# A change to a kernel

A Trainium2 kernel in Tile for eight cores. Each change is traced through the code before it is run; then its result is given, and at the end why.

## The reference

~~~python
import numpy as np
import jax
import jax.numpy as jnp
def _softmax(x, axis=-1):
    return jax.nn.softmax(x, axis=axis)
def _gelu(x):
    return jax.nn.gelu(x, approximate=True)
def _silu(x):
    return jax.nn.silu(x)
def _sigmoid(x):
    return jax.nn.sigmoid(x)
def _layernorm(x, axis=-1, eps=1e-05):
    m = jnp.mean(x, axis=axis, keepdims=True)
    v = jnp.var(x, axis=axis, keepdims=True)
    return (x - m) / jnp.sqrt(v + eps)
def _scatter_add(tgt, idx, src, axis=0):
    return tgt.at[idx].add(src)
def _segment_sum(src, seg, n):
    return jax.ops.segment_sum(src, seg, n)
kernel_name = 'mk_flamingo_gated_d1_seqx_r2_99710b'
def setup_float32(seed: int=0):
    np.random.seed(seed)
    _w = jnp.asarray
    def _rec_inputs():
        import jax
        import jax.numpy as jnp
        _rk = jax.random.key(0)
        x = -0.000125 + 0.9999 * jax.random.normal(jax.random.fold_in(_rk, 1), (4, 2048, 512), jnp.float32)
        _lenS = 2048 - jax.random.randint(jax.random.fold_in(_rk, 7), (4,), 0, max(1, 2048 // 4) + 1, jnp.int32)
        _lenS2 = 77 - jax.random.randint(jax.random.fold_in(_rk, 8), (4,), 0, max(1, 77 // 4) + 1, jnp.int32)
        _ctx_1024P = jax.random.normal(jax.random.fold_in(_rk, 11), (4, 16, 512), jnp.float32)
        _ctx_1024c = jax.random.dirichlet(jax.random.fold_in(_rk, 511), 0.3 * jnp.ones((16,), jnp.float32), (4, 77))
        _ctx_1024t = jnp.einsum('bsk,bkd->bsd', _ctx_1024c, _ctx_1024P)
        _ctx_1024t = _ctx_1024t * jax.lax.rsqrt(jnp.mean(jnp.square(_ctx_1024t)) + 1e-12) * 0.953939
        ctx_1024 = 4.13588e-05 + 0.999923 * (_ctx_1024t + 0.3 * jax.random.normal(jax.random.fold_in(_rk, 611), (4, 77, 512), jnp.float32))
        _g = jax.random.normal(jax.random.fold_in(_rk, 9001), (2, 1), jnp.float32)
        _g = jnp.sign(_g) * jnp.maximum(jnp.abs(_g), 1.0) + (_g == 0) * 1.0
        g_xattn = _g[0]
        g_ffn = _g[1]
        return (x, ctx_1024, g_xattn, g_ffn)
    x, ctx_1024, g_xattn, g_ffn = _rec_inputs()
    def _L0_xattn_setup():
        import jax, jax.numpy as jnp
        import numpy as np
        key = jax.random.key(0)
        k1, k2 = jax.random.split(key)
        hidden_states = jax.random.normal(k1, (8, 2048, 512), dtype=jnp.float32)
        visual_hidden_state = jax.random.normal(k2, (8, 512, 512), dtype=jnp.float32)
        return {'hidden_states': hidden_states, 'visual_hidden_state': visual_hidden_state}
    _L0_xattn_all = _L0_xattn_setup()
    _L0_xattn_in = {k: v for k, v in _L0_xattn_all.items() if k in ()}
    del _L0_xattn_all
    def _L0_ffn_setup():
        import jax, jax.numpy as jnp
        import numpy as np
        ALPHA = 1.0
        key = jax.random.key(0)
        ks = jax.random.split(key, 7)
        B, S, IN, OUT = (8, 4096, 512, 512)
        RANK, DDIM, UDIM = (4, 100, 50)
        return {'hidden_states': jax.random.normal(ks[0], (B, S, IN), dtype=jnp.float32), 'W': jax.random.normal(ks[1], (OUT, IN), dtype=jnp.float32) * 0.02, 'b': jax.random.normal(ks[2], (OUT,), dtype=jnp.float32) * 0.02, 'lora_down': jax.random.normal(ks[3], (RANK, DDIM), dtype=jnp.float32) * 0.1, 'lora_up': jax.random.normal(ks[4], (UDIM, RANK), dtype=jnp.float32) * 0.1, 'down_aux': jax.random.normal(ks[5], (DDIM, IN), dtype=jnp.float32) * 0.03, 'up_aux': jax.random.normal(ks[6], (OUT, UDIM), dtype=jnp.float32) * 0.03}
    _L0_ffn_all = _L0_ffn_setup()
    _L0_ffn_in = {k: v for k, v in _L0_ffn_all.items() if k in ('W', 'b', 'lora_down', 'lora_up', 'down_aux', 'up_aux')}
    del _L0_ffn_all
    return {'x': x, 'ctx_1024': ctx_1024, 'g_xattn': g_xattn, 'g_ffn': g_ffn, 'L0_ffn_W': _L0_ffn_in['W'], 'L0_ffn_b': _L0_ffn_in['b'], 'L0_ffn_lora_down': _L0_ffn_in['lora_down'], 'L0_ffn_lora_up': _L0_ffn_in['lora_up'], 'L0_ffn_down_aux': _L0_ffn_in['down_aux'], 'L0_ffn_up_aux': _L0_ffn_in['up_aux']}
def reference_float32(x, ctx_1024, g_xattn, g_ffn, L0_ffn_W, L0_ffn_b, L0_ffn_lora_down, L0_ffn_lora_up, L0_ffn_down_aux, L0_ffn_up_aux):
    import jax
    import jax.numpy as jnp
    def _L0_xattn_ref(hidden_states, visual_hidden_state):
        import jax, jax.numpy as jnp
        import numpy as np
        fusion_scores = jnp.einsum('bsd,bvd->bsv', hidden_states, visual_hidden_state)
        fusion_probs = jax.nn.softmax(fusion_scores, axis=-1)
        fusion_output = jnp.einsum('bsv,bvd->bsd', fusion_probs, visual_hidden_state)
        return fusion_output
    def _L0_ffn_ref(hidden_states, W, b, lora_down, lora_up, down_aux, up_aux):
        import jax, jax.numpy as jnp
        import numpy as np
        ALPHA = 1.0
        lilora_weight = up_aux @ (lora_up @ (lora_down @ down_aux))
        base = jnp.einsum('bsi,oi->bso', hidden_states, W) + b
        delta = jnp.einsum('bsi,oi->bso', hidden_states, lilora_weight)
        return base + ALPHA * delta
    x = x + jnp.tanh(g_xattn[0]) * _L0_xattn_ref(_layernorm(x, axis=-1), ctx_1024)
    x = x + jnp.tanh(g_ffn[0]) * _L0_ffn_ref(_layernorm(x, axis=-1), L0_ffn_W, L0_ffn_b, L0_ffn_lora_down, L0_ffn_lora_up, L0_ffn_down_aux, L0_ffn_up_aux)
    return x
_drawn_inputs = setup_float32
def setup_float32(seed=0):
    import zlib
    import numpy as np
    out = dict(_drawn_inputs(seed))
    spreads = {}
    factors = {'L0_ffn_b': 4.324,
     'L0_ffn_lora_down': 3.111,
     'L0_ffn_lora_up': 3.38,
     'L0_ffn_down_aux': 3.202,
     'L0_ffn_up_aux': 3.347}
    for name, (base, spread) in spreads.items():
        noise = np.random.default_rng([zlib.crc32(name.encode()), seed]).standard_normal(out[name].shape)
        drawn = base * np.exp(spread * noise) if base else spread * noise
        out[name] = jnp.asarray(drawn.astype(out[name].dtype))
    for name, factor in factors.items():
        out[name] = (out[name] * factor).astype(out[name].dtype)
    return out
def setup_inputs():
    return {k: jnp.asarray(v).astype(jnp.bfloat16) for k, v in setup_float32(0).items()}
def reference(**inputs):
    out = reference_float32(**{k: v.astype(jnp.float32) for k, v in inputs.items()})
    return jax.tree.map(lambda v: v.astype(jnp.bfloat16), out)
~~~

## The kernel

This version passes the check below.

~~~python
from concourse import bass, mybir
from concourse.libnrt import PhysicalAddress, get_dma_mask_from_physical, logical_to_physical_core_id
AF = mybir.ActivationFunctionType
ALU = mybir.AluOpType
BF = mybir.dt.bfloat16
F32 = mybir.dt.float32
ET = mybir.EngineType
R, T, P, D, V = 8, 8, 128, 512, 77
VE = V + 2
EPS = 1e-5
ARMS = 128
def input_shard_spec():
    return {
        "x": (("core_a", "core_b"), "hbm", None),
        "ctx_1024": (("core_a", "core_b"), None, None),
    }
def kernel(tc, ins, outs):
    nc = tc.nc
    with (
        tc.sbuf_pool(name="const", bufs=1) as cp,
        tc.sbuf_pool(name="work", bufs=3) as wp,
        tc.psum_pool(name="ps", bufs=1) as pp,
        tc.manual_schedule(engines={ET.PE, ET.DVE, ET.Activation, ET.SP, ET.Pool}),
        nc.allow_non_contiguous_dma(reason="50x4 factor read transposed"),
    ):
        body(nc, tc, cp, wp, pp, ins, outs)
class Planner:
    HOP = {ET.PE: 0.21, ET.Activation: 0.20, ET.DVE: 0.20, ET.Pool: 0.2}
    OWN = {ET.PE: 0.0, ET.Activation: 0.14, ET.DVE: 0.12, ET.Pool: 0.1}
    def __init__(self):
        self.ops, self.writer, self.readers = [], {}, {}
    def load(self, buf, at):
        self.ops.append(dict(eng=None, dur=0.0, fn=None, deps=set(), at=at, due=None))
        self.writer[buf] = len(self.ops) - 1
        self.readers[buf] = []
    def add(self, eng, dur, fn, r=(), w=(), due=None, at=0.0):
        i, deps = len(self.ops), set()
        for b in r:
            if b in self.writer:
                deps.add(self.writer[b])
        for b in w:
            if b in self.writer:
                deps.add(self.writer[b])
            deps.update(self.readers.get(b, ()))
        deps.discard(i)
        self.ops.append(dict(eng=eng, dur=dur, fn=fn, deps=deps, at=at, due=due))
        for b in r:
            self.readers.setdefault(b, []).append(i)
        for b in w:
            self.writer[b], self.readers[b] = i, []
    def hop(self, a, b):
        if a["eng"] is None:
            return 0.0
        return self.OWN[b["eng"]] if a["eng"] == b["eng"] else self.HOP[b["eng"]]
    def emit(self, filler):
        ops = self.ops
        for o in ops:
            o["late"] = 1e9 if o["due"] is None else o["due"]
        for i in reversed(range(len(ops))):
            for d in ops[i]["deps"]:
                ops[d]["late"] = min(ops[d]["late"], ops[i]["late"] - ops[i]["dur"] - self.hop(ops[d], ops[i]))
        todo = [i for i, o in enumerate(ops) if o["eng"] is not None]
        end = {i: o["at"] for i, o in enumerate(ops) if o["eng"] is None}
        free = {ET.PE: 0.7, ET.Activation: 2.2, ET.DVE: 0.9, ET.Pool: 0.0}
        order = []
        while todo:
            best = None
            for i in todo:
                o = ops[i]
                if any(d not in end for d in o["deps"]):
                    continue
                ready = max([o["at"]] + [end[d] + self.hop(ops[d], o) for d in o["deps"]])
                s = max(free[o["eng"]], ready)
                key = (round(s, 2), o["late"] - o["dur"])
                if best is None or key < best[0]:
                    best = (key, i, s)
            _, i, s = best
            o = ops[i]
            while o["eng"] == ET.PE and s < FILL_UNTIL and s - free[ET.PE] > FILL + 0.05:
                filler()
                free[ET.PE] += FILL
            dur = o["dur"]
            if o["eng"] == ET.PE:
                dur = dur * (2.0 if s < WARM_AT else 1.15)
            o["fn"]()
            end[i] = free[o["eng"]] = s + dur
            todo.remove(i)
        return end
FILL, FILL_UNTIL, WARM_AT = 0.214, 5.0, 5.0
def body(nc, tc, cp, wp, pp, ins, outs):
    x = ins["x"].rearrange("b s d -> (b s) d").rearrange("(p t) d -> p t d", p=P)
    ctx = ins["ctx_1024"].rearrange("b s d -> (b s) d")
    out = outs[0].rearrange("b s d -> (b s) d").rearrange("(r p t) d -> p r t d", r=R, p=P)
    W = ins["L0_ffn_W"].rearrange("(p c) i -> p c i", p=P)
    upa = ins["L0_ffn_up_aux"].rearrange("(p c) u -> p c u", p=P)
    def sb(shape, dt, name):
        return cp.tile(shape, dt, name=name)
    every = sb([P, T, R, D], BF, "every")
    x_sb = [sb([P, n, D], BF, f"x_sb{i}") for i, n in enumerate((1, 1, 2, 4))]
    y_sb = [sb([P, D], BF, f"y{t}") for t in range(T)]
    W_sb = [sb([P, 2, D], BF, f"w{c}") for c in range(2)]
    C = sb([VE, D], BF, "C")
    Cc = sb([V, D], BF, "Cc")
    ident = sb([P, P], BF, "ident")
    gx = sb([P, 2], BF, "gx")
    ld = sb([4, 100], BF, "ld")
    luT = sb([4, 50], BF, "luT")
    da = sb([100, D], BF, "da")
    ua = sb([P, 4, 50], BF, "ua")
    warm = sb([P, 256], BF, "warm")
    def xt(t):
        k, o = ((0, 0), (1, 0), (2, 0), (2, 1), (3, 0), (3, 1), (3, 2), (3, 3))[t]
        return x_sb[k][:, o]
    nc.sync.dma_start(out=x_sb[0][:], in_=x[:, 0:1])
    nc.scalar.dma_start(out=ld[:], in_=ins["L0_ffn_lora_down"][:, :])
    nc.sync.dma_start(out=Cc[:], in_=ctx)
    nc.scalar.dma_start(out=da[:], in_=ins["L0_ffn_down_aux"][:, :])
    nc.sync.dma_start(out=W_sb[0][:], in_=W[:, 0:2])
    nc.sync.dma_start(out=W_sb[1][:], in_=W[:, 2:4])
    nc.scalar.preload_act_table_set("natural_log_exp_and_others")
    nc.vector.memset(ident[:], 1.0)
    nc.vector.memset(warm[:], 0.0)
    nc.vector.memset(C[64:VE, :], 0.0)
    nc.sync.dma_start(out=C[0:V, :], in_=ctx)
    nc.sync.dma_start(out=C[V + 1 : V + 2, :], in_=ins["L0_ffn_b"][:].unsqueeze(0))
    nc.sync.dma_start(out=x_sb[1][:], in_=x[:, 1:2])
    nc.sync.dma_start(out=x_sb[2][:], in_=x[:, 2:4])
    nc.sync.dma_start(out=x_sb[3][:], in_=x[:, 4:8])
    nc.gpsimd.affine_select(out=ident[:], in_=ident[:], pattern=[[-1, P]], compare_op=ALU.is_equal,
                            fill=0.0, base=0, channel_multiplier=1)
    nc.gpsimd.dma_start(out=luT[:], in_=ins["L0_ffn_lora_up"][:, :].rearrange("u r -> r u"))
    nc.gpsimd.dma_start(out=gx[:, 0:1], in_=ins["g_xattn"][:].unsqueeze(0).to_broadcast([P, 1]))
    nc.gpsimd.dma_start(out=gx[:, 1:2], in_=ins["g_ffn"][:].unsqueeze(0).to_broadcast([P, 1]))
    nc.gpsimd.dma_start(out=ua[:], in_=upa)
    eps = sb([P, 1], F32, "eps")
    nc.vector.memset(eps[:], EPS)
    cT = sb([P, 4, VE], BF, "cT")
    nc.vector.memset(cT[:, :, V : V + 1], 1.0)
    nc.vector.memset(cT[:, :, V + 1 : VE], 0.0)
    pl = Planner()
    for buf, at in (("x0", 2.3), ("Cc", 2.9), ("ld", 2.6), ("da", 3.4), ("w0", 4.2), ("w1", 5.0), ("C", 5.3),
                    ("x1", 5.8), ("x2", 6.5), ("x3", 6.5), ("x4", 8), ("x5", 8), ("x6", 8), ("x7", 8),
                    ("luT", 3.0), ("gx", 4.2), ("ua", 4.7), ("ident", 1.6)):
        pl.load(buf, at)
    bank = [pp.tile([P, D], F32, name=f"bank{k}") for k in range(8)]
    tp = bank[6][:].bitcast(BF).rearrange("p (k c q) -> p k c q", k=2, c=4)
    mp = bank[7][:].bitcast(BF)
    warm_ps = bank[7][:, 256:512]
    def filler():
        nc.tensor.matmul(warm_ps, lhsT=warm[:, 0:P], rhs=warm[:], start=True, stop=True)
    NB = 4
    def rot(shape, dt, name, n=NB):
        return [sb(shape, dt, f"{name}_{k}") for k in range(n)]
    xT, E, pT, u = rot([P, 4, P], BF, "xT"), rot([P, V], F32, "E"), rot([VE, P], BF, "pT"), rot([P, D], F32, "u")
    PX, mv, b6 = rot([P, VE], BF, "PX"), rot([P, 2], F32, "mv"), rot([P, 6], F32, "b6")
    ln0, rs, nb, sm, v1, ln1, r2 = (rot([P, 1], F32, n) for n in ("ln0", "rs", "nb", "sm", "v1", "ln1", "r2"))
    pj = rot([P, V], F32, "pj")
    tg = sb([P, 2], F32, "tg")
    t1, t2 = tg[:, 0:1], tg[:, 1:2]
    WT = sb([P, 4, D], BF, "WT")
    WTc = WT[:].rearrange("p i (q c) -> p i c q", c=4)
    CW = sb([VE, D], BF, "CW")
    G = sb([V, V], BF, "G")
    A = sb([100, 50], BF, "A")
    M = sb([50, D], BF, "M")
    uT = sb([50, 4, P], BF, "uT")
    cb6, cmv, cc = sb([V, 6], F32, "cb6"), sb([V, 2], F32, "cmv"), sb([V, D], BF, "cc")
    ga, ge, gn, gs = (sb([P, 2], F32, n) for n in ("ga", "ge", "gn", "gs"))
    DV, AC, PEN = ET.DVE, ET.Activation, ET.PE
    DUE0, STEP = 9.0, 2.6
    def tile_front(t):
        k, q, Sb = t % NB, t % 2, 4 + t % 2
        kk = lambda n: f"{n}{k}"
        S = bank[Sb][:, 0:V]
        def f():
            for ic in range(4):
                nc.tensor.transpose(tp[:, q, ic, :], xt(t)[:, ic * P : (ic + 1) * P], ident[:])
        pl.add(PEN, 0.22, f, r=[f"x{t}", "ident"], w=[f"tp{q}"])
        pl.add(AC, 0.48, lambda: nc.scalar.copy(xT[k][:], tp[:, q]), r=[f"tp{q}"], w=[kk("xT")])
        pl.add(DV, 0.60, lambda: nc.vector.bn_stats(b6[k][:], xt(t)), r=[f"x{t}"], w=[kk("b6")])
        pl.add(DV, 0.075, lambda: nc.vector.bn_aggr(mv[k][:], b6[k][:]), r=[kk("b6")], w=[kk("mv")])
        pl.add(DV, 0.07, lambda: nc.vector.tensor_scalar_mul(PX[k][:, V : V + 1], mv[k][:, 0:1], -1.0),
               r=[kk("mv")], w=[kk("pxm")])
        pl.add(AC, 0.19, lambda: nc.scalar.activation(out=ln0[k][:], in_=mv[k][:, 1:2], func=AF.Ln, bias=eps[:]),
               r=[kk("mv")], w=[kk("ln0")])
        pl.add(AC, 0.10, lambda: nc.scalar.activation(out=rs[k][:], in_=ln0[k][:], func=AF.Exp, scale=-0.5),
               r=[kk("ln0")], w=[kk("rs")])
        def f():
            for ic in range(4):
                nc.tensor.matmul(S, lhsT=xT[k][:, ic, :], rhs=cT[:, ic, 0:V], start=ic == 0, stop=ic == 3)
        pl.add(PEN, 0.14, f, r=[kk("xT"), "cT"], w=[f"b{Sb}"])
        pl.add(DV, 0.145, lambda: nc.vector.reduce_max(out=nb[k][:], in_=S, axis=mybir.AxisListType.X, negate=True),
               r=[f"b{Sb}"], w=[kk("nb")])
        pl.add(DV, 0.07, lambda: nc.vector.tensor_mul(nb[k][:], nb[k][:], rs[k][:]),
               r=[kk("nb"), kk("rs")], w=[kk("nb")])
        pl.add(AC, 0.40, lambda: nc.scalar.activation(out=E[k][:], in_=S, func=AF.Exp, scale=rs[k][:], bias=nb[k][:],
                                                      accum_out=sm[k][:]),
               r=[f"b{Sb}", kk("nb"), kk("rs")], w=[kk("E"), kk("sm")])
        pl.add(DV, 0.075, lambda: nc.vector.reciprocal(sm[k][:], sm[k][:]), r=[kk("sm")], w=[kk("sm")])
        pl.add(DV, 0.23, lambda: nc.vector.tensor_scalar(out=PX[k][:, 0:V], in0=E[k][:], scalar1=sm[k][:],
                                                         scalar2=t1, op0=ALU.mult, op1=ALU.mult),
               r=[kk("E"), kk("sm"), "tg"], w=[kk("px")])
        pts = mp[0:VE, q * P : (q + 1) * P]
        pl.add(PEN, 0.06, lambda: nc.tensor.transpose(pts, PX[k][:], ident[:]),
               r=[kk("px"), kk("pxm"), "pxt", "ident"], w=[f"pts{q}"])
        pl.add(AC, 0.16, lambda: nc.scalar.copy(pT[k][:], pts), r=[f"pts{q}"], w=[kk("pT")])
    def tile_back(t):
        k, q, Sb, Zb, Ub = t % NB, t % 2, 4 + t % 2, t % 2, 2 + t % 2
        kk = lambda n: f"{n}{k}"
        S, Z, U = bank[Sb][:, 0:V], bank[Zb][:], bank[Ub][:]
        if t == 0:
            for c in range(4):
                def f(c=c):
                    for ic in range(4):
                        nc.tensor.matmul(Z.rearrange("p (q c) -> p c q", c=4)[:, c], lhsT=xT[k][:, ic, :],
                                         rhs=WTc[:, ic, c], start=c == 0 and ic == 0, stop=False,
                                         skip_group_check=True)
                pl.add(PEN, 0.22, f, r=[kk("xT"), f"WT{c}"], w=[f"b{Zb}"])
        else:
            def f():
                for ic in range(4):
                    nc.tensor.matmul(Z, lhsT=xT[k][:, ic, :], rhs=WT[:, ic, :], start=ic == 0, stop=False)
            pl.add(PEN, 0.86, f, r=[kk("xT"), "WT0", "WT1", "WT2", "WT3"], w=[f"b{Zb}"])
        pl.add(PEN, 0.22, lambda: nc.tensor.matmul(U, lhsT=ident[:], rhs=xt(t), start=True, stop=False),
               r=[f"x{t}", "ident"], w=[f"b{Ub}"])
        pl.add(PEN, 0.04, lambda: nc.tensor.matmul(S, lhsT=pT[k][0:V, :], rhs=G[:], start=False, stop=True,
                                                   skip_group_check=True),
               r=[kk("pT"), "G"], w=[f"b{Sb}"])
        pl.add(PEN, 0.22, lambda: nc.tensor.matmul(U, lhsT=pT[k][:], rhs=C[:], start=False, stop=True),
               r=[kk("pT"), "C"], w=[f"b{Ub}"])
        pl.add(PEN, 0.22, lambda: nc.tensor.matmul(Z, lhsT=pT[k][:], rhs=CW[:], start=False, stop=True,
                                                   skip_group_check=t == 0),
               r=[kk("pT"), "CW"], w=[f"b{Zb}"])
        pl.add(DV, 0.21, lambda: nc.vector.tensor_tensor_reduce(
            out=pj[k][:], in0=PX[k][:, 0:V], in1=S, scale=2.0 / D, scalar=mv[k][:, 1:2], op0=ALU.mult, op1=ALU.add,
            accum_out=v1[k][:]), r=[kk("px"), f"b{Sb}", kk("mv")], w=[kk("v1"), kk("pj")])
        pl.add(DV, 0.07, lambda: nc.vector.tensor_scalar_max(v1[k][:], v1[k][:], 0.0), r=[kk("v1")], w=[kk("v1")])
        pl.add(AC, 0.19, lambda: nc.scalar.activation(out=ln1[k][:], in_=v1[k][:], func=AF.Ln, bias=eps[:]),
               r=[kk("v1")], w=[kk("ln1")])
        pl.add(AC, 0.10, lambda: nc.scalar.activation(out=r2[k][:], in_=ln1[k][:], func=AF.Exp, scale=-0.5),
               r=[kk("ln1")], w=[kk("r2")])
        pl.add(AC, 0.48, lambda: nc.scalar.copy(u[k][:], U), r=[f"b{Ub}"], w=[kk("u")])
        pl.add(DV, 0.66, lambda: nc.vector.scalar_tensor_tensor(out=y_sb[t][:], in0=Z, scalar=r2[k][:], in1=u[k][:],
                                                                op0=ALU.mult, op1=ALU.add),
               r=[f"b{Zb}", kk("r2"), kk("u")], w=[f"y{t}"], due=DUE0 + STEP * t)
    pl.add(DV, 0.60, lambda: nc.vector.bn_stats(cb6[:], Cc[:]), r=["Cc"], w=["cb6"])
    pl.add(DV, 0.075, lambda: nc.vector.bn_aggr(cmv[:], cb6[:]), r=["cb6"], w=["cmv"])
    pl.add(DV, 0.26, lambda: nc.vector.tensor_scalar(out=cc[:], in0=Cc[:], scalar1=cmv[:, 0:1], scalar2=None,
                                                     op0=ALU.subtract), r=["Cc", "cmv"], w=["cc"])
    cTp = mp[:, 0 : 4 * (V + 1)].rearrange("p (c v) -> p c v", c=4)
    def f():
        for ic in range(4):
            nc.tensor.transpose(cTp[:, ic, 0:V], cc[:, ic * P : (ic + 1) * P], ident[0:V, 0:V])
    pl.add(PEN, 0.13, f, r=["cc", "ident"], w=["pts0", "pts1", "mpr"])
    pl.add(DV, 0.225, lambda: nc.vector.tensor_copy(cT[:, :, 0:V], cTp[:, :, 0:V]), r=["pts0", "pts1", "mpr"],
           w=["cT"])
    pl.add(AC, 0.1, lambda: nc.scalar.activation(out=ga[:], in_=gx[:], func=AF.Abs), r=["gx"], w=["ga"])
    pl.add(AC, 0.1, lambda: nc.scalar.activation(out=ge[:], in_=ga[:], func=AF.Exp, scale=-2.0), r=["ga"], w=["ge"])
    pl.add(AC, 0.1, lambda: nc.scalar.activation(out=gs[:], in_=gx[:], func=AF.Sign), r=["gx"], w=["gs"])
    pl.add(DV, 0.07, lambda: nc.vector.tensor_scalar(out=gn[:], in0=ge[:], scalar1=-1.0, scalar2=1.0, op0=ALU.mult,
                                                     op1=ALU.add), r=["ge"], w=["gn"])
    pl.add(DV, 0.07, lambda: nc.vector.tensor_scalar_add(ge[:], ge[:], 1.0), r=["ge"], w=["ge"])
    pl.add(DV, 0.07, lambda: nc.vector.tensor_mul(gn[:], gn[:], gs[:]), r=["gn", "gs"], w=["gn"])
    pl.add(DV, 0.08, lambda: nc.vector.reciprocal(ge[:], ge[:]), r=["ge"], w=["ge"])
    pl.add(DV, 0.07, lambda: nc.vector.tensor_mul(tg[:], gn[:], ge[:]), r=["gn", "ge"], w=["tg"])
    def f():
        for k in range(NB):
            nc.vector.tensor_copy(PX[k][:, V + 1 : VE], t2)
    pl.add(DV, 0.28, f, r=["tg"], w=["pxt"])
    A_ps = bank[5][0:100, 0:50]
    pl.add(PEN, 0.03, lambda: nc.tensor.matmul(A_ps, lhsT=ld[:], rhs=luT[:], start=True, stop=True),
           r=["ld", "luT"], w=["b5"])
    pl.add(AC, 0.1, lambda: nc.scalar.copy(A[:], A_ps), r=["b5"], w=["A"])
    M_ps = bank[1][0:50, :]
    pl.add(PEN, 0.22, lambda: nc.tensor.matmul(M_ps, lhsT=A[:], rhs=da[:], start=True, stop=True),
           r=["A", "da"], w=["b1"])
    pl.add(AC, 0.48, lambda: nc.scalar.copy(M[:], M_ps), r=["b1"], w=["M"])
    uT_ps = bank[5][0:50, 0:256].bitcast(BF).rearrange("p (c q) -> p c q", c=4)
    def f():
        for c in range(4):
            nc.tensor.transpose(uT_ps[:, c, :], ua[:, c, :], ident[:])
    pl.add(PEN, 0.22, f, r=["ua", "ident"], w=["b5"])
    pl.add(DV, 0.33, lambda: nc.vector.tensor_copy(uT[:], uT_ps), r=["b5"], w=["uT"])
    tile_front(0)
    for c, b in enumerate((2, 3, 1, 5)):
        wps = bank[b][:].rearrange("p (i q) -> p i q", i=4)
        def f(c=c, wps=wps):
            for ic in range(4):
                nc.tensor.matmul(wps[:, ic, :], lhsT=W_sb[c // 2][:, c % 2, ic * P : (ic + 1) * P], rhs=ident[:],
                                 start=ic == 0, stop=False, skip_group_check=True)
        pl.add(PEN, 0.22, f, r=[f"w{c // 2}", "ident"], w=[f"b{b}"])
        def f(c=c, wps=wps):
            for ic in range(4):
                nc.tensor.matmul(wps[:, ic, :], lhsT=M[:, ic * P : (ic + 1) * P], rhs=uT[:, c, :],
                                 start=False, stop=True, skip_group_check=True)
        pl.add(PEN, 0.22, f, r=["M", "uT"], w=[f"b{b}"])
        if c % 2:
            pl.add(DV, 0.66, lambda c=c, wps=wps: nc.vector.tensor_scalar_mul(WTc[:, :, c], wps, t2),
                   r=[f"b{b}", "tg"], w=[f"WT{c}"])
        else:
            pl.add(AC, 0.57, lambda c=c, wps=wps: nc.scalar.mul(WTc[:, :, c], wps, t2),
                   r=[f"b{b}", "tg"], w=[f"WT{c}"])
    G_ps = bank[7][0:V, 256 : 256 + V]
    def f():
        for ic in range(4):
            nc.tensor.matmul(G_ps, lhsT=cT[:, ic, 0:V], rhs=cT[:, ic, 0:V], start=ic == 0, stop=ic == 3)
    pl.add(PEN, 0.14, f, r=["cT"], w=["g7"])
    pl.add(AC, 0.12, lambda: nc.scalar.mul(G[:], G_ps, 0.5), r=["g7"], w=["G"])
    CW_ps = bank[3][0:VE, :]
    CW_v = CW_ps.rearrange("p (q c) -> p c q", c=4)
    for c in range(4):
        def f(c=c):
            for ic in range(4):
                nc.tensor.matmul(CW_v[:, c], lhsT=cT[:, ic, :], rhs=WTc[:, ic, c], start=c == 0 and ic == 0,
                                 stop=c == 3 and ic == 3, skip_group_check=True)
        pl.add(PEN, 0.22, f, r=["cT", f"WT{c}"], w=["b3"])
    pl.add(AC, 0.48, lambda: nc.scalar.copy(CW[:], CW_ps), r=["b3"], w=["CW"])
    for t in range(T):
        if t:
            tile_front(t)
        tile_back(t)
    pl.emit(filler)
    gather(nc, tc, every, y_sb, out)
def gather(nc, tc, every, y_sb, out):
    with tc.collective(replica_groups=[list(range(R))], shared_outs=[every[:]], sems=T) as cc_:
        for arm in tc.SwitchCoreId([ET.Pool, ET.SP], n=ARMS):
            rank = arm.logical % R
            def phys(r):
                return logical_to_physical_core_id(arm.logical - rank + r, arm.node_id_4, trn_type="TRN2")
            root = phys(0)
            if rank == 0:
                cc_.wait_entry_barrier(synchronizes=[every[:]])
                n = sum(bin(get_dma_mask_from_physical(phys(r), root)).count("1") for r in range(1, R))
                for t in range(T):
                    nc.sync.dma_start(out=out[:, 0, t], in_=y_sb[t][:])
                    cc_.wait_inc(cc_.sems[t], n, acquire=[every[:, t]])
                    nc.sync.dma_start(out=out[:, 1:R, t], in_=every[:, t, 1:R])
            else:
                pa = PhysicalAddress.from_phys(root, node_id=arm.node_id_4)
                mask = get_dma_mask_from_physical(phys(rank), root)
                for t in range(T):
                    cc_.remote_dma(
                        every[:, t, rank], y_sb[t][:], remote_sem=cc_.sems[t],
                        pid=pa.pnc, routing_id=pa.rid, dma_engine_mask=mask,
                    )
~~~

## The check

Each version is built for the chip and then run in the instruction-level simulator with its race detector on. The run must end, and the outputs must be finite and agree with the reference within bounds. A version can fail by a data race, a semaphore race, a deadlock, NaN or inf, wrong values, a read of memory that it has not written, or a refusal by the build. The simulator fills memory that was never written with NaN and refuses most reads of bytes that still belong to an earlier tile. Tile gives a tile its slot at its first write; tiles of one tag take their slots in the order in which the code first writes them, while other ready work may be reordered; a deadlock over slots is found when the kernel is built.

## Change 1, to the kernel above

~~~diff
--- before.py
+++ after.py
@@ -9,6 +9,7 @@
 VE = V + 2
 EPS = 1e-5
 ARMS = 128
+GROUPS = (1, 4), (4, 8)
 def input_shard_spec():
     return {
         "x": (("core_a", "core_b"), "hbm", None),
@@ -64,17 +65,17 @@
         free = {ET.PE: 0.7, ET.Activation: 2.2, ET.DVE: 0.9, ET.Pool: 0.0}
         order = []
         while todo:
-            best = None
+            cand = []
             for i in todo:
                 o = ops[i]
                 if any(d not in end for d in o["deps"]):
                     continue
                 ready = max([o["at"]] + [end[d] + self.hop(ops[d], o) for d in o["deps"]])
                 s = max(free[o["eng"]], ready)
-                key = (round(s, 2), o["late"] - o["dur"])
-                if best is None or key < best[0]:
-                    best = (key, i, s)
-            _, i, s = best
+                cand.append((s + o["dur"], s, o["late"] - o["dur"], i))
+            ect, _, _, i = min(cand)
+            eng = ops[i]["eng"]
+            _, s, i = min((late, s, i) for _, s, late, i in cand if ops[i]["eng"] == eng and s < ect)
             o = ops[i]
             while o["eng"] == ET.PE and s < FILL_UNTIL and s - free[ET.PE] > FILL + 0.05:
                 filler()
@@ -91,8 +92,8 @@
     x = ins["x"].rearrange("b s d -> (b s) d").rearrange("(p t) d -> p t d", p=P)
     ctx = ins["ctx_1024"].rearrange("b s d -> (b s) d")
     out = outs[0].rearrange("b s d -> (b s) d").rearrange("(r p t) d -> p r t d", r=R, p=P)
-    W = ins["L0_ffn_W"].rearrange("(p c) i -> p c i", p=P)
-    upa = ins["L0_ffn_up_aux"].rearrange("(p c) u -> p c u", p=P)
+    W = ins["L0_ffn_W"].rearrange("(c p) i -> p c i", p=P)
+    upa = ins["L0_ffn_up_aux"].rearrange("(c p) u -> p c u", p=P)
     def sb(shape, dt, name):
         return cp.tile(shape, dt, name=name)
     every = sb([P, T, R, D], BF, "every")
@@ -111,36 +112,36 @@
     def xt(t):
         k, o = ((0, 0), (1, 0), (2, 0), (2, 1), (3, 0), (3, 1), (3, 2), (3, 3))[t]
         return x_sb[k][:, o]
-    nc.sync.dma_start(out=x_sb[0][:], in_=x[:, 0:1])
-    nc.scalar.dma_start(out=ld[:], in_=ins["L0_ffn_lora_down"][:, :])
-    nc.sync.dma_start(out=Cc[:], in_=ctx)
-    nc.scalar.dma_start(out=da[:], in_=ins["L0_ffn_down_aux"][:, :])
-    nc.sync.dma_start(out=W_sb[0][:], in_=W[:, 0:2])
-    nc.sync.dma_start(out=W_sb[1][:], in_=W[:, 2:4])
     nc.scalar.preload_act_table_set("natural_log_exp_and_others")
     nc.vector.memset(ident[:], 1.0)
     nc.vector.memset(warm[:], 0.0)
     nc.vector.memset(C[64:VE, :], 0.0)
+    nc.sync.dma_start(out=Cc[:], in_=ctx)
+    nc.sync.dma_start(out=x_sb[0][:], in_=x[:, 0:1])
+    nc.sync.dma_start(out=ld[:], in_=ins["L0_ffn_lora_down"][:, :])
+    nc.sync.dma_start(out=da[:], in_=ins["L0_ffn_down_aux"][:, :])
+    nc.sync.dma_start(out=ua[:], in_=upa)
+    nc.sync.dma_start(out=W_sb[0][:], in_=W[:, 0:2])
+    nc.sync.dma_start(out=W_sb[1][:], in_=W[:, 2:4])
     nc.sync.dma_start(out=C[0:V, :], in_=ctx)
     nc.sync.dma_start(out=C[V + 1 : V + 2, :], in_=ins["L0_ffn_b"][:].unsqueeze(0))
     nc.sync.dma_start(out=x_sb[1][:], in_=x[:, 1:2])
     nc.sync.dma_start(out=x_sb[2][:], in_=x[:, 2:4])
     nc.sync.dma_start(out=x_sb[3][:], in_=x[:, 4:8])
+    nc.gpsimd.dma_start(out=gx[:, 0:1], in_=ins["g_xattn"][:].unsqueeze(0).to_broadcast([P, 1]))
+    nc.gpsimd.dma_start(out=gx[:, 1:2], in_=ins["g_ffn"][:].unsqueeze(0).to_broadcast([P, 1]))
     nc.gpsimd.affine_select(out=ident[:], in_=ident[:], pattern=[[-1, P]], compare_op=ALU.is_equal,
                             fill=0.0, base=0, channel_multiplier=1)
     nc.gpsimd.dma_start(out=luT[:], in_=ins["L0_ffn_lora_up"][:, :].rearrange("u r -> r u"))
-    nc.gpsimd.dma_start(out=gx[:, 0:1], in_=ins["g_xattn"][:].unsqueeze(0).to_broadcast([P, 1]))
-    nc.gpsimd.dma_start(out=gx[:, 1:2], in_=ins["g_ffn"][:].unsqueeze(0).to_broadcast([P, 1]))
-    nc.gpsimd.dma_start(out=ua[:], in_=upa)
     eps = sb([P, 1], F32, "eps")
     nc.vector.memset(eps[:], EPS)
     cT = sb([P, 4, VE], BF, "cT")
     nc.vector.memset(cT[:, :, V : V + 1], 1.0)
     nc.vector.memset(cT[:, :, V + 1 : VE], 0.0)
     pl = Planner()
-    for buf, at in (("x0", 2.3), ("Cc", 2.9), ("ld", 2.6), ("da", 3.4), ("w0", 4.2), ("w1", 5.0), ("C", 5.3),
-                    ("x1", 5.8), ("x2", 6.5), ("x3", 6.5), ("x4", 8), ("x5", 8), ("x6", 8), ("x7", 8),
-                    ("luT", 3.0), ("gx", 4.2), ("ua", 4.7), ("ident", 1.6)):
+    for buf, at in (("Cc", 2.3), ("x0", 2.85), ("ld", 2.9), ("da", 3.55), ("ua", 3.8), ("w0", 4.6), ("w1", 5.4),
+                    ("C", 5.7), ("x1", 6.1), ("x2", 6.9), ("x3", 6.9), ("x4", 8.5), ("x5", 8.5), ("x6", 8.5),
+                    ("x7", 8.5), ("luT", 3.4), ("gx", 3.0), ("ident", 2.0)):
         pl.load(buf, at)
     bank = [pp.tile([P, D], F32, name=f"bank{k}") for k in range(8)]
     tp = bank[6][:].bitcast(BF).rearrange("p (k c q) -> p k c q", k=2, c=4)
@@ -151,14 +152,16 @@
     NB = 4
     def rot(shape, dt, name, n=NB):
         return [sb(shape, dt, f"{name}_{k}") for k in range(n)]
-    xT, E, pT, u = rot([P, 4, P], BF, "xT"), rot([P, V], F32, "E"), rot([VE, P], BF, "pT"), rot([P, D], F32, "u")
-    PX, mv, b6 = rot([P, VE], BF, "PX"), rot([P, 2], F32, "mv"), rot([P, 6], F32, "b6")
+    xT, E, pT, u = rot([P, 4, P], BF, "xT"), rot([P, V], BF, "E"), rot([VE, P], BF, "pT"), rot([P, D], F32, "u")
+    PXa = sb([P, NB, VE], BF, "PX")
+    PX = [PXa[:, k] for k in range(NB)]
+    mv, b6 = rot([P, 2], F32, "mv"), rot([P, 6], F32, "b6")
     ln0, rs, nb, sm, v1, ln1, r2 = (rot([P, 1], F32, n) for n in ("ln0", "rs", "nb", "sm", "v1", "ln1", "r2"))
     pj = rot([P, V], F32, "pj")
     tg = sb([P, 2], F32, "tg")
     t1, t2 = tg[:, 0:1], tg[:, 1:2]
     WT = sb([P, 4, D], BF, "WT")
-    WTc = WT[:].rearrange("p i (q c) -> p i c q", c=4)
+    WTc = WT[:].rearrange("p i (c q) -> p i c q", c=4)
     CW = sb([VE, D], BF, "CW")
     G = sb([V, V], BF, "G")
     A = sb([100, 50], BF, "A")
@@ -201,36 +204,39 @@
                                                          scalar2=t1, op0=ALU.mult, op1=ALU.mult),
                r=[kk("E"), kk("sm"), "tg"], w=[kk("px")])
         pts = mp[0:VE, q * P : (q + 1) * P]
-        pl.add(PEN, 0.06, lambda: nc.tensor.transpose(pts, PX[k][:], ident[:]),
+        pl.add(PEN, 0.06, lambda: nc.tensor.transpose(pts, PX[k], ident[:]),
                r=[kk("px"), kk("pxm"), "pxt", "ident"], w=[f"pts{q}"])
         pl.add(AC, 0.16, lambda: nc.scalar.copy(pT[k][:], pts), r=[f"pts{q}"], w=[kk("pT")])
     def tile_back(t):
         k, q, Sb, Zb, Ub = t % NB, t % 2, 4 + t % 2, t % 2, 2 + t % 2
         kk = lambda n: f"{n}{k}"
         S, Z, U = bank[Sb][:, 0:V], bank[Zb][:], bank[Ub][:]
+        H = [slice(0, 256), slice(256, 512)] if t == 0 else [slice(0, 512)]
+        zb = [f"b{Zb}", f"b{Zb}h"] if t == 0 else [f"b{Zb}"]
         if t == 0:
             for c in range(4):
                 def f(c=c):
                     for ic in range(4):
-                        nc.tensor.matmul(Z.rearrange("p (q c) -> p c q", c=4)[:, c], lhsT=xT[k][:, ic, :],
+                        nc.tensor.matmul(Z.rearrange("p (c q) -> p c q", c=4)[:, c], lhsT=xT[k][:, ic, :],
                                          rhs=WTc[:, ic, c], start=c == 0 and ic == 0, stop=False,
                                          skip_group_check=True)
-                pl.add(PEN, 0.22, f, r=[kk("xT"), f"WT{c}"], w=[f"b{Zb}"])
+                pl.add(PEN, 0.22, f, r=[kk("xT"), f"WT{c}"], w=[zb[c // 2]])
         else:
             def f():
                 for ic in range(4):
                     nc.tensor.matmul(Z, lhsT=xT[k][:, ic, :], rhs=WT[:, ic, :], start=ic == 0, stop=False)
-            pl.add(PEN, 0.86, f, r=[kk("xT"), "WT0", "WT1", "WT2", "WT3"], w=[f"b{Zb}"])
+            pl.add(PEN, 0.86, f, r=[kk("xT"), "WT0", "WT1", "WT2", "WT3"], w=[f"b{Zb}", f"b{Zb}h"])
         pl.add(PEN, 0.22, lambda: nc.tensor.matmul(U, lhsT=ident[:], rhs=xt(t), start=True, stop=False),
-               r=[f"x{t}", "ident"], w=[f"b{Ub}"])
+               r=[f"x{t}", "ident"], w=[f"b{Ub}", f"b{Ub}h"])
         pl.add(PEN, 0.04, lambda: nc.tensor.matmul(S, lhsT=pT[k][0:V, :], rhs=G[:], start=False, stop=True,
                                                    skip_group_check=True),
                r=[kk("pT"), "G"], w=[f"b{Sb}"])
         pl.add(PEN, 0.22, lambda: nc.tensor.matmul(U, lhsT=pT[k][:], rhs=C[:], start=False, stop=True),
                r=[kk("pT"), "C"], w=[f"b{Ub}"])
-        pl.add(PEN, 0.22, lambda: nc.tensor.matmul(Z, lhsT=pT[k][:], rhs=CW[:], start=False, stop=True,
-                                                   skip_group_check=t == 0),
-               r=[kk("pT"), "CW"], w=[f"b{Zb}"])
+        for h, sl in enumerate(H):
+            pl.add(PEN, 0.22 / len(H), lambda sl=sl: nc.tensor.matmul(
+                Z[:, sl], lhsT=pT[k][:], rhs=CW[:, sl], start=False, stop=True, skip_group_check=t == 0),
+                r=[kk("pT"), f"CW{h}"] if t == 0 else [kk("pT"), "CW0", "CW1"], w=[zb[h]])
         pl.add(DV, 0.21, lambda: nc.vector.tensor_tensor_reduce(
             out=pj[k][:], in0=PX[k][:, 0:V], in1=S, scale=2.0 / D, scalar=mv[k][:, 1:2], op0=ALU.mult, op1=ALU.add,
             accum_out=v1[k][:]), r=[kk("px"), f"b{Sb}", kk("mv")], w=[kk("v1"), kk("pj")])
@@ -240,9 +246,10 @@
         pl.add(AC, 0.10, lambda: nc.scalar.activation(out=r2[k][:], in_=ln1[k][:], func=AF.Exp, scale=-0.5),
                r=[kk("ln1")], w=[kk("r2")])
         pl.add(AC, 0.48, lambda: nc.scalar.copy(u[k][:], U), r=[f"b{Ub}"], w=[kk("u")])
-        pl.add(DV, 0.66, lambda: nc.vector.scalar_tensor_tensor(out=y_sb[t][:], in0=Z, scalar=r2[k][:], in1=u[k][:],
-                                                                op0=ALU.mult, op1=ALU.add),
-               r=[f"b{Zb}", kk("r2"), kk("u")], w=[f"y{t}"], due=DUE0 + STEP * t)
+        for h, sl in enumerate(H):
+            pl.add(DV, 0.12 + 0.54 / len(H), lambda sl=sl: nc.vector.scalar_tensor_tensor(
+                out=y_sb[t][:, sl], in0=Z[:, sl], scalar=r2[k][:], in1=u[k][:, sl], op0=ALU.mult, op1=ALU.add),
+                r=[zb[h], kk("r2"), kk("u")], w=[f"y{t}{h}"], due=DUE0 + STEP * t)
     pl.add(DV, 0.60, lambda: nc.vector.bn_stats(cb6[:], Cc[:]), r=["Cc"], w=["cb6"])
     pl.add(DV, 0.075, lambda: nc.vector.bn_aggr(cmv[:], cb6[:]), r=["cb6"], w=["cmv"])
     pl.add(DV, 0.26, lambda: nc.vector.tensor_scalar(out=cc[:], in0=Cc[:], scalar1=cmv[:, 0:1], scalar2=None,
@@ -263,10 +270,8 @@
     pl.add(DV, 0.07, lambda: nc.vector.tensor_mul(gn[:], gn[:], gs[:]), r=["gn", "gs"], w=["gn"])
     pl.add(DV, 0.08, lambda: nc.vector.reciprocal(ge[:], ge[:]), r=["ge"], w=["ge"])
     pl.add(DV, 0.07, lambda: nc.vector.tensor_mul(tg[:], gn[:], ge[:]), r=["gn", "ge"], w=["tg"])
-    def f():
-        for k in range(NB):
-            nc.vector.tensor_copy(PX[k][:, V + 1 : VE], t2)
-    pl.add(DV, 0.28, f, r=["tg"], w=["pxt"])
+    pl.add(DV, 0.07, lambda: nc.vector.tensor_copy(PXa[:, :, V + 1 : VE],
+                                                   t2.unsqueeze(1).to_broadcast([P, NB, 1])), r=["tg"], w=["pxt"])
     A_ps = bank[5][0:100, 0:50]
     pl.add(PEN, 0.03, lambda: nc.tensor.matmul(A_ps, lhsT=ld[:], rhs=luT[:], start=True, stop=True),
            r=["ld", "luT"], w=["b5"])
@@ -288,18 +293,18 @@
             for ic in range(4):
                 nc.tensor.matmul(wps[:, ic, :], lhsT=W_sb[c // 2][:, c % 2, ic * P : (ic + 1) * P], rhs=ident[:],
                                  start=ic == 0, stop=False, skip_group_check=True)
-        pl.add(PEN, 0.22, f, r=[f"w{c // 2}", "ident"], w=[f"b{b}"])
+        pl.add(PEN, 0.22, f, r=[f"w{c // 2}", "ident"], w=[f"b{b}", f"b{b}h"])
         def f(c=c, wps=wps):
             for ic in range(4):
                 nc.tensor.matmul(wps[:, ic, :], lhsT=M[:, ic * P : (ic + 1) * P], rhs=uT[:, c, :],
                                  start=False, stop=True, skip_group_check=True)
-        pl.add(PEN, 0.22, f, r=["M", "uT"], w=[f"b{b}"])
+        pl.add(PEN, 0.22, f, r=["M", "uT"], w=[f"b{b}", f"b{b}h"])
         if c % 2:
             pl.add(DV, 0.66, lambda c=c, wps=wps: nc.vector.tensor_scalar_mul(WTc[:, :, c], wps, t2),
-                   r=[f"b{b}", "tg"], w=[f"WT{c}"])
+                   r=[f"b{b}", f"b{b}h", "tg"], w=[f"WT{c}"])
         else:
             pl.add(AC, 0.57, lambda c=c, wps=wps: nc.scalar.mul(WTc[:, :, c], wps, t2),
-                   r=[f"b{b}", "tg"], w=[f"WT{c}"])
+                   r=[f"b{b}", f"b{b}h", "tg"], w=[f"WT{c}"])
     G_ps = bank[7][0:V, 256 : 256 + V]
     def f():
         for ic in range(4):
@@ -307,14 +312,15 @@
     pl.add(PEN, 0.14, f, r=["cT"], w=["g7"])
     pl.add(AC, 0.12, lambda: nc.scalar.mul(G[:], G_ps, 0.5), r=["g7"], w=["G"])
     CW_ps = bank[3][0:VE, :]
-    CW_v = CW_ps.rearrange("p (q c) -> p c q", c=4)
+    CW_v = CW_ps.rearrange("p (c q) -> p c q", c=4)
     for c in range(4):
         def f(c=c):
             for ic in range(4):
                 nc.tensor.matmul(CW_v[:, c], lhsT=cT[:, ic, :], rhs=WTc[:, ic, c], start=c == 0 and ic == 0,
                                  stop=c == 3 and ic == 3, skip_group_check=True)
-        pl.add(PEN, 0.22, f, r=["cT", f"WT{c}"], w=["b3"])
-    pl.add(AC, 0.48, lambda: nc.scalar.copy(CW[:], CW_ps), r=["b3"], w=["CW"])
+        pl.add(PEN, 0.22, f, r=["cT", f"WT{c}"], w=["b3" if c < 2 else "b3h"])
+    pl.add(AC, 0.30, lambda: nc.scalar.copy(CW[:, 0:256], CW_ps[:, 0:256]), r=["b3"], w=["CW0"])
+    pl.add(DV, 0.38, lambda: nc.vector.tensor_copy(CW[:, 256:512], CW_ps[:, 256:512]), r=["b3h"], w=["CW1"])
     for t in range(T):
         if t:
             tile_front(t)
@@ -322,7 +328,7 @@
     pl.emit(filler)
     gather(nc, tc, every, y_sb, out)
 def gather(nc, tc, every, y_sb, out):
-    with tc.collective(replica_groups=[list(range(R))], shared_outs=[every[:]], sems=T) as cc_:
+    with tc.collective(replica_groups=[list(range(R))], shared_outs=[every[:]], sems=2 * T) as cc_:
         for arm in tc.SwitchCoreId([ET.Pool, ET.SP], n=ARMS):
             rank = arm.logical % R
             def phys(r):
@@ -330,16 +336,18 @@
             root = phys(0)
             if rank == 0:
                 cc_.wait_entry_barrier(synchronizes=[every[:]])
-                n = sum(bin(get_dma_mask_from_physical(phys(r), root)).count("1") for r in range(1, R))
+                def count(rs):
+                    return sum(bin(get_dma_mask_from_physical(phys(r), root)).count("1") for r in rs)
                 for t in range(T):
                     nc.sync.dma_start(out=out[:, 0, t], in_=y_sb[t][:])
-                    cc_.wait_inc(cc_.sems[t], n, acquire=[every[:, t]])
-                    nc.sync.dma_start(out=out[:, 1:R, t], in_=every[:, t, 1:R])
+                    for h, (a, b) in enumerate(GROUPS):
+                        cc_.wait_inc(cc_.sems[2 * t + h], count(range(a, b)), acquire=[every[:, t, a:b]])
+                        nc.sync.dma_start(out=out[:, a:b, t], in_=every[:, t, a:b])
             else:
                 pa = PhysicalAddress.from_phys(root, node_id=arm.node_id_4)
                 mask = get_dma_mask_from_physical(phys(rank), root)
                 for t in range(T):
                     cc_.remote_dma(
-                        every[:, t, rank], y_sb[t][:], remote_sem=cc_.sems[t],
+                        every[:, t, rank], y_sb[t][:], remote_sem=cc_.sems[2 * t + (rank >= GROUPS[1][0])],
                         pid=pa.pnc, routing_id=pa.rid, dma_engine_mask=mask,
                     )
~~~

### Trace

1. The diff, hunk by hunk:
   - `GROUPS` is new.
   - `emit` now picks the engine with the earliest completion, then takes the lowest `late - dur` on that engine among ops with `s < ect`.
   - `W` and `upa` become `(c p)`.
   - DMAs are reordered and all of `ld`, `da`, `ua` go on SP. Load times change.
   - `E` becomes BF. `PX` becomes slices of one tile `PXa`.
   - `WTc`, `CW_v` and Z become `(c q)`.
   - Tile 0's Z is tracked as `b0`/`b0h`, bank 3's CW as `b3`/`b3h`, copied as `CW0` (Activation) and `CW1` (DVE). The last matmul and the y write of tile 0 are split in two.
   - The `pxt` copy becomes one broadcast.
   - The gather has 16 semaphores and two groups.

2. Layout. `W_sb[c // 2][:, c % 2]` now holds row `c*128+p`. The transposing matmul gives `wps[i, ic, q]`, and `WTc[:, :, c]` is columns `c*128..c*128+127`. `ua[:, c]` holds the same rows, so `uT[:, c, :]` matches. Z, CW and y then share natural column order with `C` and the bias. This closes.

3. `PXa`. Slice k starts at 158k bytes, a multiple of 2, so it is element-aligned as the Trainium skill's SBUF page requires. The broadcast source `[P, NB, 1]` has step 0 on an input only. Columns 0..76, 77 and 78 have writers px, pxm and pxt, and the transpose lists all three. `E` in BF keeps a float32 `sm`. This closes.

4. Gather. Rank 3 signals `sems[2t]`, rank 4 signals `sems[2t+1]`. The root waits `count(range(1,4))` and `count(range(4,8))` on those two. For t=0 they are 0 and 1, for t=4 they are 8 and 9, for t=7 they are 14 and 15, the last of 16. Each acquire covers the slice then stored. This closes.

5. The bank halves raise a question. `start=c == 0 and ic == 0` is the only `start` for CW in bank 3 and for tile 0's Z in bank 0. Formerly c=0..3 all wrote `"b3"`, so the planner chained them by writer. Now `w=["b3" if c < 2 else "b3h"]` chains c0 to c1 and c2 to c3 only. Nothing in the planner orders c2 after c0. Can `emit` put c2 first? Tile orders accesses as they are emitted, so emission order decides the bits.

6. Latest times, backwards from `DUE0` = 9.0:
   - y halves (0.39) start by 8.61; the CW matmul halves end by 8.41 and start by 8.30.
   - CW0 and CW1 end by 8.09. CW0 (0.30) starts by 7.79, CW1 (0.38) by 7.71.
   - CW c1 ends by 7.59, so c0 starts by 7.15. CW c3 ends by 7.51, so c2 starts by 7.07.
   - WT0 ends by 6.94 and starts by 6.37. WT2 ends by 6.86 and starts by 6.29. WT1 must precede both halves (it reads `b3` and `b3h`), so it ends by 6.86 and starts by 6.20.
   - Second W matmuls (M with uT) start by 5.95 (c0), 5.78 (c1), 5.87 (c2), 5.44 (c3, whose bank 5 is reused by tile 1's S). First W matmul of c2 starts by 5.65.

   Could another use make WT0 tighter? Bank 2 is reused by tile 0's U: u starts by 7.93, U's two matmuls by 7.51 and 7.29, which gives WT0 7.08, looser than 6.94. Tile 0's Z is looser still. So c2 is the more urgent of the two halves throughout.

7. Forward times. `luT` arrives at 3.4, A is copied by about 3.8, M's matmul ends about 4.4, and M is copied by about 5.1, so the second W matmuls are ready near 5.3. c0 and c1 have had `w0` since 4.6, and their first matmuls come before. c2's first matmul waits for bank 1 (M's copy, near 5.3) and `w1` (5.4).
   - Near 5.3 PE offers c1's second (5.78), c0's second (5.95) and, at s = 5.4, c2's first (5.65). `ect` for c1 is 5.52, so c2's first is eligible. Of c0 and c1, at most c1 goes ahead of it.
   - Among c0, c1 and c2, next by lateness come c1 (5.78), c2's second (5.87), then c0's second (5.95). If M is later, all of these shift together and the ranking stays.
   So c2's second matmul is emitted before c0's.

8. Activation then sees WT2 ready about 6.36 and WT0 about 6.61. WT2 has the earlier ready time and the lower lateness (6.29 against 6.37), so it goes first, ending about 6.93. WT0 ends about 7.50. WT1 on DVE ends about 6.8. CW c2 is ready about 7.14 and CW c0 about 7.71. CW c2 is emitted first, and Z c2 follows in PE's gap before c0. Even with PE busy past both, c2's lower lateness would put CW c2 first. The order does not rest on a hundredth.

9. Consequence in bank 3. The last TensorE writes there were W for c=1, which set the bits on all columns. CW c2 has `start=False`, so by the Trainium skill's PSUM page it adds to the stale W values in columns 256..383. CW's third quarter is finite but wrong.

10. Consequence in bank 0. Z c2 is written without `start`; with clear bits it overwrites. Z c0 then comes with `start=True`, which clears the bits of the whole 2 KiB bank, data kept. The later `Z[:, 256:512]` matmul with CW, `start=False`, overwrites c2's columns instead of adding. The x·W term of tile 0 is lost there. W plus the enlarged low-rank factor gives that term a size comparable to x or above it, far beyond rounding. `skip_group_check` keeps the group check away from both banks.

11. Remaining places. The Activation and DVE copies of the CW halves share bank 3; Tile serializes two engines on one bank of a tensor. Tiles 1..7 write both `b{Zb}` and `b{Zb}h` (and the same for U) first, so WAR edges on both halves hold. The filler writes bank 7 columns 256..511 like `G_ps`, but G becomes ready about 4.6 and ends no earlier than about 4.9 cold; a filler after it would need an op starting before 5.0 with a gap above 0.26, so none fits on these figures.

12. Weighing. Splitting the buffer names removed the edge that kept the bit-clearing matmul first, and the new urgency rule favours the second half. The values stay finite: stale additions in CW and a lost partial sum in tile 0's Z. A NaN from bank 0's unwritten data is the smaller alternative, if its bits began set. Wrong values are the forecast.

Verdict before the run: it gives wrong values (chance of passing: 14 in 100).

### Result

The version gave wrong values.

~~~text
AssertionError: relative error 2.424952e-02 > 2e-2
assert 0.024249516701358633 < 0.02
~~~

## Trying a fix

Steps 5 to 9 found it: `CW_v` quarter c=2 runs before c=0's `start` and adds to stale W. An estimate of one such quarter is about 0.022, near 0.0242 against 0.02. Step 10's bank 0 lacks the same edge. Quarter c=0 must precede both halves.

~~~diff
--- before.py
+++ after.py
@@ -221,5 +221,5 @@
                                          rhs=WTc[:, ic, c], start=c == 0 and ic == 0, stop=False,
                                          skip_group_check=True)
-                pl.add(PEN, 0.22, f, r=[kk("xT"), f"WT{c}"], w=[zb[c // 2]])
+                pl.add(PEN, 0.22, f, r=[kk("xT"), f"WT{c}"], w=zb if c == 0 else [zb[c // 2]])
         else:
             def f():
@@ -319,5 +319,5 @@
                 nc.tensor.matmul(CW_v[:, c], lhsT=cT[:, ic, :], rhs=WTc[:, ic, c], start=c == 0 and ic == 0,
                                  stop=c == 3 and ic == 3, skip_group_check=True)
-        pl.add(PEN, 0.22, f, r=["cT", f"WT{c}"], w=["b3" if c < 2 else "b3h"])
+        pl.add(PEN, 0.22, f, r=["cT", f"WT{c}"], w=["b3", "b3h"] if c == 0 else ["b3" if c < 2 else "b3h"])
     pl.add(AC, 0.30, lambda: nc.scalar.copy(CW[:, 0:256], CW_ps[:, 0:256]), r=["b3"], w=["CW0"])
     pl.add(DV, 0.38, lambda: nc.vector.tensor_copy(CW[:, 256:512], CW_ps[:, 256:512]), r=["b3h"], w=["CW1"])
~~~

With c=0 writing both names, c=1 and c=2 each depend on it, so the bank-clearing `start` is emitted first in bank 3 and in bank 0. The halves stay separate afterwards, and all earlier dependencies remain. The edge makes WT0 more urgent, so other operations may be reordered; a second ordering fault could appear, but no further unguarded `start` is evident. Memory and semaphore counts do not change. Chance of passing: 88 in 100.

The patched version passed the check.

The run shows that the two added edges together bring the error within bounds; no run tested either alone, and the patched version was not run on a chip. The patch cures the fault: c=0 now precedes c=2 in both banks. It gives up the freedom to begin the second half as soon as WT2 is ready, while the later split stays. Another place to mend is the `start` flag, tied to whichever quarter is emitted first.

## Why change 1 failed

The deciding rule is on the Trainium skill's PSUM page: `start` clears the written bits of the whole 2 KiB bank in the quadrants written, and a matmul without it adds where a bit is set and overwrites where it is clear. In the kernel before the change all four quarters wrote one planner name, which kept c=0 first. By the same page a chip would return wrong numbers without an error (not run).

The trace in hindsight. Steps 5 and 9 decided it: the split names, then the bits. Two statements are too strong. Step 6's "throughout" does not hold for tile 0's Z, where c=0 and c=2 have the same late start (7.86), so step 8's order there rests on the gap alone. Step 7's "ready near 5.3" leaves out uT: after A is copied, `M_ps` and `uT_ps` both need PE at 0.44 cold, so the later of their two copies ends no earlier than about 5.4 and the second W matmuls are ready no earlier than about 5.6. As step 7 says, a later M shifts them together and the ranking stays.

Recounted: the late starts 7.15 and 7.07, 6.37 and 6.29, 5.95 and 5.87 follow from the printed durations and hops. The ready times 6.36, 6.61, 7.14 and 7.71 rest on step 7's estimate and are too early; only their order carries the argument.

The failing run reported a finite error, so step 12's alternative did not occur. The try's estimate for one stale CW quarter favours bank 3 if the metric is a norm. The patch orders both banks. Step 11's filler argument rests on estimated times.

To carry over. When a planner's dependency name for a PSUM bank is split in two, check that the one matmul with `start` still precedes every other write of its accumulation to that bank under the new priority rule. The written bits are cleared by the whole bank, not by the half.
